# A change to a kernel

A Trainium2 kernel in Tile for eight cores. Each change is traced through the code before it is run; then its result is given, and at the end why.

## The inputs

From the reference program:

~~~python
kernel_name = 'mk_metaformer_d1_conv_nchw2048_r4_c02cf1'
_drawn_inputs = setup_float32
def setup_float32(seed: int=0):
    np.random.seed(seed)
    _w = jnp.asarray
    def _rec_inputs():
        import jax
        import jax.numpy as jnp
        _gk = jax.random.key(0)
        x = -0.0002221 + 1 * jax.random.normal(jax.random.fold_in(_gk, 1), (16, 512, 24, 8), jnp.float32)
        return x
    x = _rec_inputs()
    def _L0_conv_setup():
        import jax, jax.numpy as jnp
        from jax import lax
        import numpy as np
        B, C, H, W = (16, 512, 24, 8)
        CR = C // 8
        key = jax.random.key(0)
        k1, k2, k3, k4 = jax.random.split(key, 4)
        x = jax.random.normal(k1, (B, C, H, W), dtype=jnp.float32)
        fc1_w = jax.random.normal(k2, (CR, C), dtype=jnp.float32) * (1.0 / np.sqrt(C))
        fc2_w = jax.random.normal(k3, (C, CR), dtype=jnp.float32) * (1.0 / np.sqrt(CR))
        sa_w = jax.random.normal(k4, (1, 2, 7, 7), dtype=jnp.float32) * 0.1
        return {'x': x, 'fc1_w': fc1_w, 'fc2_w': fc2_w, 'sa_w': sa_w}
    _L0_conv_all = _L0_conv_setup()
    _L0_conv_in = {k: v for k, v in _L0_conv_all.items() if k in ('fc1_w', 'fc2_w', 'sa_w')}
    del _L0_conv_all
    def _L0_ffn_setup():
        import jax, jax.numpy as jnp
        import numpy as np
        EPS = 1e-05
        def _bitlinear(x, w):
            rms = jax.lax.rsqrt(jnp.maximum(jnp.mean(w * w), EPS))
            w_quant = jnp.clip(jnp.round(w * rms), -1.0, 1.0) / rms
            w_quant = jax.lax.stop_gradient(w_quant - w) + w
            scale = 127.0 / jnp.maximum(jnp.max(jnp.abs(x), axis=-1, keepdims=True), EPS)
            x_quant = jnp.clip(jnp.round(x * scale), -128.0, 127.0) / scale
            x_quant = jax.lax.stop_gradient(x_quant - x) + x
            return jnp.einsum('bsd,fd->bsf', x_quant, w_quant)
        key = jax.random.key(0)
        k1, k2, k3 = jax.random.split(key, 3)
        n_embd, d_ff = (512, 2048)
        B, S = (4, 512)
        x = jax.random.normal(k1, (B, S, n_embd), dtype=jnp.float32)
        w1 = jax.random.normal(k2, (d_ff, n_embd), dtype=jnp.float32) * 0.02
        w2 = jax.random.normal(k3, (n_embd, d_ff), dtype=jnp.float32) * 0.02
        return {'x': x, 'w1': w1, 'w2': w2}
    _L0_ffn_all = _L0_ffn_setup()
    _L0_ffn_in = {k: v for k, v in _L0_ffn_all.items() if k in ('w1', 'w2')}
    del _L0_ffn_all
    return {'x': x, 'L0_conv_fc1_w': _L0_conv_in['fc1_w'], 'L0_conv_fc2_w': _L0_conv_in['fc2_w'], 'L0_conv_sa_w': _L0_conv_in['sa_w'], 'L0_ffn_w1': _L0_ffn_in['w1'], 'L0_ffn_w2': _L0_ffn_in['w2']}
def setup_float32(seed=0):
    import zlib
    import numpy as np
    out = dict(_drawn_inputs(seed))
    spreads = {}
    factors = {}
    for name, (base, spread) in spreads.items():
        noise = np.random.default_rng([zlib.crc32(name.encode()), seed]).standard_normal(out[name].shape)
        drawn = base * np.exp(spread * noise) if base else spread * noise
        out[name] = jnp.asarray(drawn.astype(out[name].dtype))
    for name, factor in factors.items():
        out[name] = (out[name] * factor).astype(out[name].dtype)
    return out
def setup_inputs():
    return {k: jnp.asarray(v).astype(jnp.bfloat16) for k, v in setup_float32(0).items()}
~~~

## The kernel

This version passes the check below.

~~~python
import concourse.bass as bass
from concourse import mybir
from concourse.masks import make_identity
F32 = mybir.dt.float32
BF = mybir.dt.bfloat16
FP16 = mybir.dt.float16
ALU = mybir.AluOpType
ACT = mybir.ActivationFunctionType
AX = mybir.AxisListType
MAGIC = 1536.0
MESH = ("core_a", "core_b", "hbm")
PIECES = {0: [(0, 0, 128), (1, 0, 64)], 1: [(1, 64, 128), (2, 0, 128)]}
def input_shard_spec():
    return {
        "x": (MESH, None, None, None),
        "L0_ffn_w1": (MESH, None),
        "L0_ffn_w2": (None, MESH),
    }
def kernel(tc, ins, outs):
    nc = tc.nc
    x, fc1, fc2, saw = ins["x"], ins["L0_conv_fc1_w"], ins["L0_conv_fc2_w"], ins["L0_conv_sa_w"]
    w1, w2 = ins["L0_ffn_w1"], ins["L0_ffn_w2"]
    out = outs[0]
    V, S, T, G, SY = nc.vector, nc.scalar, nc.tensor, nc.gpsimd, nc.sync
    with (
        tc.sbuf_pool(name="const", bufs=1) as cp,
        tc.tile_pool(name="dram", bufs=1, space=bass.MemoryType.DRAM) as dp,
        tc.psum_pool(name="ps", bufs=1) as pp,
    ):
        def psA(shape, dt, name):
            return pp.tile(shape, dt, tag="A", bufs=4, name=name)
        def psT(shape, dt, name):
            return pp.tile(shape, dt, tag="T", bufs=2, name=name)
        def psB(shape, dt, name):
            return pp.tile(shape, dt, tag="B", bufs=1, name=name)
        def psM(shape, dt, name):
            return pp.tile(shape, dt, tag="M", bufs=1, name=name)
        def sb(shape, dt, name, bufs=None, tag=None):
            return cp.tile(shape, dt, name=name, tag=tag or name, bufs=bufs or 1)
        sumall = sb([1, 8, 2], F32, "sumall")
        w1all = sb([128, 8, 4, 256], BF, "w1all")
        w2all = sb([128, 8, 2, 512], BF, "w2all")
        gath = [sb([128, 8, 4, 192], BF, f"gath{b}") for b in range(2)]
        xs = sb([128, 4, 384], BF, "xs")
        xv = x.rearrange("b (p j) h w -> p b j (h w)", j=4)
        w1r = sb([128, 2, 512], BF, "w1r")
        w2r = sb([128, 4, 256], BF, "w2r")
        fc1r = sb([64, 512], BF, "fc1r")
        fc2r = sb([128, 4, 64], BF, "fc2r")
        sar = sb([1, 98], BF, "sar")
        SY.dma_start(out=xs[:, :, 0:192], in_=xv[:, 0])
        S.dma_start(out=w1r[:], in_=w1.rearrange("(i p) c -> p i c", i=2))
        SY.dma_start(out=xs[:, :, 192:384], in_=xv[:, 1])
        S.dma_start(out=w2r[:], in_=w2.rearrange("(p j) f -> p j f", j=4))
        SY.dma_start(out=sar[:], in_=saw.rearrange("a c h w -> a (c h w)"))
        SY.dma_start(out=fc1r[:], in_=fc1[:, :])
        SY.dma_start(out=fc2r[:], in_=fc2.rearrange("(p j) r -> p j r", j=4))
        idf = sb([128, 128], F32, "idf")
        make_identity(nc, idf[:])
        idb = sb([128, 128], BF, "idb")
        V.tensor_copy(idb[:], idf[:])
        idh = sb([128, 128], FP16, "idh")
        V.tensor_copy(idh[:], idf[:])
        rev = sb([96, 96], BF, "rev")
        G.memset(rev[:], 0.0)
        G.affine_select(out=rev[:], in_=rev[:], compare_op=ALU.not_equal, fill=1.0,
                        base=-95, pattern=[[1, 96]], channel_multiplier=1)
        ones = sb([128, 128], F32, "ones")
        V.memset(ones[:], 1.0)
        sel = sb([128, 3, 2], BF, "sel")
        V.memset(sel[:], 0.0)
        V.memset(sel[:, 0, 0:1], 1.0)
        V.memset(sel[0:64, 1, 0:1], 1.0)
        V.memset(sel[64:128, 1, 1:2], 1.0)
        V.memset(sel[:, 2, 1:2], 1.0)
        nhalf = sb([128, 1], F32, "nhalf")
        V.memset(nhalf[:], -0.5)
        phalf = sb([128, 2], F32, "phalf")
        V.memset(phalf[:], 0.5)
        NP = 47 * 15
        pad = sb([1, 2, 47, 15], BF, "pad")
        V.memset(pad[:], 0.0)
        sav = sar[:].rearrange("o (c h w) -> o c h w", c=2, h=7)
        for ch, scl in ((0, 1.0 / 1024.0), (1, 0.5)):
            V.tensor_scalar(out=pad[:, ch, 20:27, 4:11], in0=sav[:, ch], scalar1=scl, scalar2=None, op0=ALU.mult)
        pd = dp.tile([1, 2 * NP], BF, name="pd")
        SY.dma_start(out=pd[:], in_=pad[:].rearrange("o c a b -> o (c a b)"))
        thalf = []
        for hf in range(2):
            t = sb([96, 2, 360], BF, f"thalf{hf}")
            for ch in range(2):
                src = pd[0:1, 0:1].copy()
                src = bass.AP(tensor=src.tensor, offset=src.offset + ch * NP + hf * 12 * 15,
                              ap=[[15, 12], [1, 8], [1, 353]])
                SY.dma_start(out=t[:, ch, 0:353], in_=src)
            tcmp = sb([96, 2, 24, 8], BF, f"tcmp{hf}")
            G.tensor_copy(tcmp[:], t[:].rearrange("p c (h w) -> p c h w", w=15)[:, :, :, 0:8])
            thalf.append(tcmp[:].rearrange("p c h w -> p c (h w)"))
        tz = {}
        for name, b, prow, t0, nt, c0 in (("A", 0, 0, 0, 128, 0), ("B", 0, 0, 128, 64, 0),
                                          ("C", 1, 64, 0, 64, 64), ("D", 1, 0, 64, 128, 64)):
            tt = sb([128, 2, 256], BF, f"tz{name}")
            G.memset(tt[:], 0.0)
            pt = psT([128, 2, 192], BF, "tzp")
            for ch in range(2):
                for hf in range(2):
                    T.matmul(
                        pt[prow:prow + nt, ch, 96 * (1 - hf):96 * (1 - hf) + 96],
                        lhsT=thalf[hf][:, ch, t0:t0 + nt],
                        rhs=rev[:], is_transpose=True)
            V.tensor_copy(tt[prow:prow + nt, :, c0:c0 + 192], pt[prow:prow + nt, :, :])
            tz[name] = tt
        pt = psT([128, 4, 64], BF, "fc1p")
        for j in range(4):
            T.transpose(pt[:, j, :], fc1r[:, j:512:4], idb[0:64, 0:64])
        fc1T = sb([128, 4, 64], BF, "fc1T")
        S.copy(fc1T[:], pt[:])
        pt = psT([64, 4, 128], BF, "fc2p")
        for j in range(4):
            T.transpose(pt[:, j, :], fc2r[:, j, :], idb[:])
        fc2T = sb([64, 512], BF, "fc2T")
        S.copy(fc2T[:], pt[:].rearrange("p j c -> p (j c)"))
        cc_cm = tc.collective(
            replica_groups=[list(range(8))],
            shared_outs=[sumall[:], w1all[:], w2all[:], gath[0][:], gath[1][:]], sems=5)
        cc = cc_cm.__enter__()
        ssum = sb([128, 2], F32, "ssum")
        sq = sb([128, 1024], BF, "sq", bufs=2)
        S.activation(sq[:], w1r[:].rearrange("p i c -> p (i c)"), ACT.Square, accum_out=ssum[:, 0:1])
        sq = sb([128, 1024], BF, "sq", bufs=2)
        S.activation(sq[:], w2r[:].rearrange("p i c -> p (i c)"), ACT.Square, accum_out=ssum[:, 1:2])
        pm = psM([1, 2], F32, "pm_sum")
        T.matmul(pm[:], lhsT=ones[:, 0:1], rhs=ssum[:], start=True, stop=True)
        mysum = sb([1, 2], F32, "mysum")
        V.tensor_copy(mysum[:], pm[:])
        inc = cc.remote_dma_broadcast_einops(sumall[:], mysum[:], remote_sem=cc.sems[0], repeat="R p f -> S p R f")
        cc.wait_inc(cc.sems[0], inc, acquire=[sumall[:]])
        w1t = sb([128, 4, 256], BF, "w1t")
        pt = psT([128, 4, 256], BF, "w1p")
        for j in range(4):
            for i in range(2):
                T.transpose(pt[:, j, i * 128:(i + 1) * 128], w1r[:, i, j:512:4], idb[:])
        S.copy(w1t[:], pt[:])
        w2t = sb([128, 2, 512], BF, "w2t")
        pt = psT([128, 2, 512], BF, "w2p")
        for j in range(4):
            for i in range(2):
                T.transpose(pt[:, i, j * 128:(j + 1) * 128], w2r[:, j, i * 128:(i + 1) * 128], idb[:])
        S.copy(w2t[:], pt[:])
        pm = psM([128, 16], F32, "pm_bc")
        T.matmul(pm[:], lhsT=ones[0:1, :], rhs=sumall[:].rearrange("o r k -> o (r k)"), start=True, stop=True)
        gg = sb([128, 2], F32, "gg")
        V.tensor_reduce(gg[:], pm[:].rearrange("p (r k) -> p k r", k=2), axis=AX.X, op=ALU.add)
        V.tensor_scalar(out=gg[:], in0=gg[:], scalar1=1.0 / (2048 * 512), scalar2=1e-5, op0=ALU.mult, op1=ALU.max)
        gs = sb([128, 2], F32, "gs")
        G.tensor_tensor(out=gs[:], in0=gg[:], in1=phalf[:], op=ALU.pow)
        th = sb([128, 2, 2], F32, "th")
        V.tensor_scalar(out=th[:, 0, :], in0=gs[:], scalar1=0.5, scalar2=None, op0=ALU.mult)
        V.tensor_scalar(out=th[:, 1, :], in0=gs[:], scalar1=-0.5, scalar2=None, op0=ALU.mult)
        wq = []
        for k, (wt, allt, pat) in enumerate(((w1t, w1all, "R p j f -> S p R j f"), (w2t, w2all, "R p j f -> S p R j f"))):
            sh = list(wt.shape)
            pos = sb(sh, BF, f"wpos{k}")
            neg = sb(sh, BF, f"wneg{k}")
            q = sb(sh, BF, f"wq{k}")
            V.tensor_scalar(out=pos[:], in0=wt[:], scalar1=th[:, 0, k:k + 1], scalar2=None, op0=ALU.is_gt)
            V.tensor_scalar(out=neg[:], in0=wt[:], scalar1=th[:, 1, k:k + 1], scalar2=None, op0=ALU.is_lt)
            V.tensor_tensor(out=q[:], in0=pos[:], in1=neg[:], op=ALU.subtract)
            fl = allt[:].rearrange("p r a b -> p r (a b)")
            inc = cc.remote_dma_broadcast_einops(fl, q[:].rearrange("p a b -> p (a b)"),
                                                 remote_sem=cc.sems[1 + k], repeat="R p f -> S p R f")
            cc.wait_inc(cc.sems[1 + k], inc, acquire=[allt[:]])
        xt, xn = [], []
        pT = [pp.tile([128, 2, 384], BF, tag="A", bufs=4, name=f"xnT{h}") for h in range(2)]
        for c in range(3):
            px = psT([128, 512], BF, "xp")
            for j in range(4):
                T.transpose(px[:, j * 128:(j + 1) * 128], xs[:, j, c * 128:(c + 1) * 128], idb[:])
            xtc = sb([128, 512], BF, f"xt{c}")
            S.copy(xtc[:], px[:])
            st = sb([128, 6], F32, f"st{c}")
            V.bn_stats(st[:], px[:])
            mv = sb([128, 2], F32, f"mv{c}")
            V.bn_aggr(mv[:], st[:])
            V.tensor_scalar(out=mv[:, 1:2], in0=mv[:, 1:2], scalar1=1e-6, scalar2=None, op0=ALU.add)
            rs = sb([128, 1], F32, f"rs{c}")
            G.tensor_tensor(out=rs[:], in0=mv[:, 1:2], in1=nhalf[:], op=ALU.pow)
            xnc = sb([128, 512], BF, f"xn{c}")
            V.tensor_scalar(out=xnc[:], in0=xtc[:], scalar1=mv[:, 0:1], scalar2=rs[:], op0=ALU.subtract, op1=ALU.mult)
            for j in range(4):
                T.transpose(pT[j // 2][:, j % 2, c * 128:(c + 1) * 128], xnc[:, j * 128:(j + 1) * 128], idb[:])
            xt.append(xtc)
            xn.append(xnc)
        x1 = [sb([128, 512], BF, f"x1_{c}") for c in range(3)]
        y2 = [sb([128, 512], BF, f"y2_{c}") for c in range(3)]
        ssb = [sb([128, 2], BF, f"ssb{c}") for c in range(3)]
        for b in range(2):
            pool = sb([128, 4, 2], BF, f"pool{b}")
            pv = psM([128, 4], F32, "pm_avg")
            cs = [c for c, _, _ in PIECES[b]]
            for j in range(4):
                for n, c in enumerate(cs):
                    T.matmul(pv[:, j:j + 1], lhsT=xn[c][:, j * 128:(j + 1) * 128], rhs=sel[:, c, b:b + 1],
                             start=(n == 0), stop=(n == len(cs) - 1))
            S.mul(pool[:, :, 0], pv[:], 1.0 / 192.0)
            for h in range(2):
                V.tensor_reduce(pool[:, 2 * h:2 * h + 2, 1], pT[h][:, :, b * 192:(b + 1) * 192], axis=AX.X, op=ALU.max)
            ph = psM([64, 2], F32, "pm_h")
            for j in range(4):
                T.matmul(ph[:], lhsT=fc1T[:, j, :], rhs=pool[:, j, :], start=(j == 0), stop=(j == 3))
            hr = sb([64, 2], F32, f"hr{b}")
            V.tensor_scalar(out=hr[:], in0=ph[:], scalar1=0.0, scalar2=None, op0=ALU.max)
            hb = sb([64, 128], BF, f"hb{b}")
            V.tensor_scalar(out=hb[:], in0=ones[0:64, :], scalar1=hr[:, 0:1], scalar2=hr[:, 1:2], op0=ALU.mult, op1=ALU.add)
            pc = psA([128, 512], F32, "pca")
            T.matmul(pc[:], lhsT=hb[:], rhs=fc2T[:], start=True, stop=True)
            tca = sb([128, 512], BF, f"tca{b}")
            S.activation(tca[:], pc[:], ACT.Tanh, scale=0.5)
            acc = sb([128, 2], F32, f"acc{b}")
            for n, (c, p0, p1) in enumerate(PIECES[b]):
                V.scalar_tensor_tensor(out=y2[c][p0:p1, :], in0=tca[p0:p1, :], scalar=1.0, in1=xn[c][p0:p1, :],
                                       op0=ALU.add, op1=ALU.mult, accum_out=acc[p0:p1, n:n + 1])
                V.tensor_copy(ssb[c][p0:p1, 0:1], acc[p0:p1, n:n + 1])
                V.tensor_reduce(ssb[c][p0:p1, 1:2], y2[c][p0:p1, :], axis=AX.X, op=ALU.max)
            pg = psM([128, 2], F32, "pm_g")
            for n in range(2):
                k = 0
                for tn, (c, p0, p1) in zip("AB" if b == 0 else "CD", PIECES[b]):
                    for ch in range(2):
                        T.matmul(pg[:, n:n + 1], lhsT=tz[tn][p0:p1, ch, n * 128:(n + 1) * 128],
                                 rhs=ssb[c][p0:p1, ch:ch + 1], start=(k == 0), stop=(k == 3))
                        k += 1
            tg = sb([128, 2], F32, f"tg{b}")
            S.activation(tg[:], pg[:], ACT.Tanh, scale=0.5)
            V.tensor_scalar(out=tg[:], in0=tg[:], scalar1=0.25, scalar2=0.25, op0=ALU.mult, op1=ALU.add)
            for n, (c, p0, p1) in enumerate(PIECES[b]):
                V.scalar_tensor_tensor(out=x1[c][p0:p1, :], in0=y2[c][p0:p1, :], scalar=tg[p0:p1, n:n + 1],
                                       in1=xt[c][p0:p1, :], op0=ALU.mult, op1=ALU.add)
        w1v = w1all[:].rearrange("p r j f -> p j r f")
        oT = [sb([128, 4, 192], BF, f"oT{b}") for b in range(2)]
        for c in range(3):
            st = sb([128, 6], F32, f"st2{c}")
            V.bn_stats(st[:], x1[c][:])
            mv = sb([128, 2], F32, f"mv2{c}")
            V.bn_aggr(mv[:], st[:])
            V.tensor_scalar(out=mv[:, 1:2], in0=mv[:, 1:2], scalar1=1e-5, scalar2=None, op0=ALU.add)
            rs = sb([128, 1], F32, f"rs2{c}")
            G.tensor_tensor(out=rs[:], in0=mv[:, 1:2], in1=nhalf[:], op=ALU.pow)
            xc = sb([128, 512], BF, f"xc{c}")
            V.tensor_scalar(out=xc[:], in0=x1[c][:], scalar1=mv[:, 0:1], scalar2=None, op0=ALU.subtract)
            am = sb([128, 4], F32, f"am{c}")
            V.tensor_reduce(am[:, 0:1], xc[:], axis=AX.X, op=ALU.max, apply_absolute_value=True)
            V.tensor_scalar(out=am[:, 1:2], in0=am[:, 0:1], scalar1=rs[:], scalar2=1e-5, op0=ALU.mult, op1=ALU.max)
            V.reciprocal(am[:, 2:3], am[:, 1:2])
            V.tensor_scalar(out=am[:, 3:4], in0=am[:, 2:3], scalar1=rs[:], scalar2=127.0, op0=ALU.mult, op1=ALU.mult)
            q1 = sb([128, 512], FP16, f"q1{c}")
            V.tensor_scalar(out=q1[:], in0=xc[:], scalar1=am[:, 3:4], scalar2=MAGIC, op0=ALU.mult, op1=ALU.add)
            k1 = sb([128, 1], F32, f"k1{c}")
            V.tensor_scalar(out=k1[:], in0=am[:, 1:2], scalar1=gs[:, 0:1], scalar2=1.0 / 127.0, op0=ALU.mult, op1=ALU.mult)
            pq = psT([128, 4, 128], FP16, "q1p")
            for j in range(4):
                T.transpose(pq[:, j, :], q1[:, j * 128:(j + 1) * 128], idh[:])
            q1T = sb([128, 4, 128], BF, f"q1T{c}")
            V.tensor_scalar(out=q1T[:], in0=pq[:], scalar1=-MAGIC, scalar2=None, op0=ALU.add)
            h = sb([128, 2048], BF, f"h{c}")
            hm = sb([128, 8], F32, f"hm{c}")
            for n in range(4):
                pa = psA([128, 512], F32, "pa")
                for j in range(4):
                    T.matmul(pa[:], lhsT=q1T[:, j, :], rhs=w1v[:, j, 2 * n:2 * n + 2, :], start=(j == 0), stop=(j == 3))
                S.activation(h[:, n * 512:(n + 1) * 512], pa[:], ACT.Gelu, scale=k1[:])
                V.tensor_reduce(hm[:, n:n + 1], h[:, n * 512:(n + 1) * 512], axis=AX.X, op=ALU.max, apply_absolute_value=True)
            V.tensor_reduce(hm[:, 4:5], hm[:, 0:4], axis=AX.X, op=ALU.max)
            V.tensor_scalar(out=hm[:, 5:6], in0=hm[:, 4:5], scalar1=1e-5, scalar2=1.0 / 127.0, op0=ALU.max, op1=ALU.mult)
            V.reciprocal(hm[:, 6:7], hm[:, 5:6])
            V.tensor_scalar(out=hm[:, 7:8], in0=hm[:, 5:6], scalar1=gs[:, 1:2], scalar2=None, op0=ALU.mult)
            q2 = sb([128, 2048], FP16, f"q2{c}")
            V.tensor_scalar(out=q2[:], in0=h[:], scalar1=hm[:, 6:7], scalar2=MAGIC, op0=ALU.mult, op1=ALU.add)
            q2T = sb([128, 16, 128], BF, f"q2T{c}")
            for hf in range(2):
                pq = psT([128, 8, 128], FP16, "q2p")
                for k in range(8):
                    T.transpose(pq[:, k, :], q2[:, (hf * 8 + k) * 128:(hf * 8 + k + 1) * 128], idh[:])
                if hf == 0:
                    S.activation(q2T[:, 0:8, :], pq[:], ACT.Copy, bias=-MAGIC)
                else:
                    V.tensor_scalar(out=q2T[:, 8:16, :], in0=pq[:], scalar1=-MAGIC, scalar2=None, op0=ALU.add)
            po = psB([128, 512], F32, "po")
            for k in range(16):
                T.matmul(po[:], lhsT=q2T[:, k, :], rhs=w2all[:, k // 2, k % 2, :], start=(k == 0), stop=(k == 15))
            o = sb([128, 512], BF, f"o{c}")
            V.scalar_tensor_tensor(out=o[:], in0=po[:], scalar=hm[:, 7:8], in1=x1[c][:], op0=ALU.mult, op1=ALU.add)
            pq = psT([128, 4, 128], BF, "op")
            for j in range(4):
                T.transpose(pq[:, j, :], o[:, j * 128:(j + 1) * 128], idb[:])
            if c == 0:
                S.copy(oT[0][:, :, 0:128], pq[:])
            elif c == 1:
                S.copy(oT[0][:, :, 128:192], pq[:, :, 0:64])
                S.copy(oT[1][:, :, 0:64], pq[:, :, 64:128])
            else:
                S.copy(oT[1][:, :, 64:192], pq[:])
            if c >= 1:
                b = c - 1
                inc = cc.remote_dma_broadcast_einops(
                    gath[b][:].rearrange("p r j t -> p r (j t)"), oT[b][:].rearrange("p j t -> p (j t)"),
                    remote_sem=cc.sems[3 + b], repeat="R p f -> S p R f")
                cc.wait_inc(cc.sems[3 + b], inc, acquire=[gath[b][:]])
        cc_cm.__exit__(None, None, None)
        ov = out.rearrange("(r b) (p j) h w -> b p r (j h w)", b=2, j=4)
        for b in range(2):
            SY.dma_start(out=ov[b], in_=gath[b][:].rearrange("p r j t -> p r (j t)"))
~~~

## The check

Each version is built for the chip and then run in the instruction-level simulator with its race detector on. The run must end, and the outputs must be finite and agree with the reference within bounds. A version can fail by a data race, a semaphore race, a deadlock, NaN or inf, wrong values, a read of memory that it has not written, or a refusal by the build. The simulator fills memory that was never written with NaN and refuses most reads of bytes that still belong to an earlier tile. Tile gives a tile its slot at its first write; tiles of one tag take their slots in the order in which the code first writes them, while other ready work may be reordered; a deadlock over slots is found when the kernel is built. The race detector takes semaphore waits and drains, with what follows from them, as order. Queue order serves between TensorE's matmuls and transposes, except in the row-tile case below; on another engine it does not order a compute instruction's write after an earlier compute instruction's read, whatever the distance. It also counts as data races, when nothing orders them, two engines on one PSUM bank and 32-partition quadrant, reads included; two matmuls from different row tiles of one tiling mode into one bank and quadrant; and two Pool instructions in which different Q7 cores both read or both write the same 16 partitions, the cores being counted from each operand's start partition. A wait on an engine's compute instruction covers its earlier compute instructions. Most reads of SBUF or PSUM bytes last written under another tensor's name are refused, padding included.

## Change 1, to the kernel above

~~~diff
--- before.py
+++ after.py
@@ -1,5 +1,10 @@
 import concourse.bass as bass
 from concourse import mybir
+from concourse.libnrt import (
+    PhysicalAddress,
+    get_dma_mask_from_physical,
+    logical_to_physical_core_id,
+)
 from concourse.masks import make_identity
 F32 = mybir.dt.float32
 BF = mybir.dt.bfloat16
@@ -35,26 +40,38 @@
             return pp.tile(shape, dt, tag="B", bufs=1, name=name)
         def psM(shape, dt, name):
             return pp.tile(shape, dt, tag="M", bufs=1, name=name)
-        def sb(shape, dt, name, bufs=None, tag=None):
-            return cp.tile(shape, dt, name=name, tag=tag or name, bufs=bufs or 1)
+        def sb(shape, dt, name):
+            return cp.tile(shape, dt, name=name, tag=name, bufs=1)
         sumall = sb([1, 8, 2], F32, "sumall")
         w1all = sb([128, 8, 4, 256], BF, "w1all")
         w2all = sb([128, 8, 2, 512], BF, "w2all")
-        gath = [sb([128, 8, 4, 192], BF, f"gath{b}") for b in range(2)]
-        xs = sb([128, 4, 384], BF, "xs")
+        gath = [sb([128, 8, 768], BF, "gath0"), sb([128, 8, 384], BF, "gath1a"), sb([128, 8, 384], BF, "gath1b")]
+        xs = sb([128, 2, 4, 192], BF, "xs")
         xv = x.rearrange("b (p j) h w -> p b j (h w)", j=4)
         w1r = sb([128, 2, 512], BF, "w1r")
         w2r = sb([128, 4, 256], BF, "w2r")
         fc1r = sb([64, 512], BF, "fc1r")
         fc2r = sb([128, 4, 64], BF, "fc2r")
-        sar = sb([1, 98], BF, "sar")
-        SY.dma_start(out=xs[:, :, 0:192], in_=xv[:, 0])
+        pad = sb([94, 15], BF, "pad")
+        V.memset(pad[:], 0.0)
         S.dma_start(out=w1r[:], in_=w1.rearrange("(i p) c -> p i c", i=2))
-        SY.dma_start(out=xs[:, :, 192:384], in_=xv[:, 1])
-        S.dma_start(out=w2r[:], in_=w2.rearrange("(p j) f -> p j f", j=4))
-        SY.dma_start(out=sar[:], in_=saw.rearrange("a c h w -> a (c h w)"))
-        SY.dma_start(out=fc1r[:], in_=fc1[:, :])
+        SY.dma_start(out=w2r[:], in_=w2.rearrange("(p j) f -> p j f", j=4))
+        S.dma_start(out=xs[:, 0], in_=xv[:, 0])
+        SY.dma_start(out=xs[:, 1], in_=xv[:, 1])
+        for ch in range(2):
+            G.dma_start(out=pad[ch * 47 + 20:ch * 47 + 27, 4:11], in_=saw[0, ch])
+        S.dma_start(out=fc1r[:], in_=fc1[:, :])
         SY.dma_start(out=fc2r[:], in_=fc2.rearrange("(p j) r -> p j r", j=4))
+        cc_cm = tc.collective(
+            replica_groups=[list(range(8))],
+            shared_outs=[sumall[:], w1all[:], w2all[:], *[g[:] for g in gath]], sems=6)
+        cc = cc_cm.__enter__()
+        ones = sb([128, 128], F32, "ones")
+        V.memset(ones[:], 1.0)
+        nhalf = sb([128, 1], F32, "nhalf")
+        V.memset(nhalf[:], -0.5)
+        phalf = sb([128, 2], F32, "phalf")
+        V.memset(phalf[:], 0.5)
         idf = sb([128, 128], F32, "idf")
         make_identity(nc, idf[:])
         idb = sb([128, 128], BF, "idb")
@@ -65,76 +82,53 @@
         G.memset(rev[:], 0.0)
         G.affine_select(out=rev[:], in_=rev[:], compare_op=ALU.not_equal, fill=1.0,
                         base=-95, pattern=[[1, 96]], channel_multiplier=1)
-        ones = sb([128, 128], F32, "ones")
-        V.memset(ones[:], 1.0)
         sel = sb([128, 3, 2], BF, "sel")
         V.memset(sel[:], 0.0)
         V.memset(sel[:, 0, 0:1], 1.0)
         V.memset(sel[0:64, 1, 0:1], 1.0)
         V.memset(sel[64:128, 1, 1:2], 1.0)
         V.memset(sel[:, 2, 1:2], 1.0)
-        nhalf = sb([128, 1], F32, "nhalf")
-        V.memset(nhalf[:], -0.5)
-        phalf = sb([128, 2], F32, "phalf")
-        V.memset(phalf[:], 0.5)
-        NP = 47 * 15
-        pad = sb([1, 2, 47, 15], BF, "pad")
-        V.memset(pad[:], 0.0)
-        sav = sar[:].rearrange("o (c h w) -> o c h w", c=2, h=7)
-        for ch, scl in ((0, 1.0 / 1024.0), (1, 0.5)):
-            V.tensor_scalar(out=pad[:, ch, 20:27, 4:11], in0=sav[:, ch], scalar1=scl, scalar2=None, op0=ALU.mult)
-        pd = dp.tile([1, 2 * NP], BF, name="pd")
-        SY.dma_start(out=pd[:], in_=pad[:].rearrange("o c a b -> o (c a b)"))
-        thalf = []
-        for hf in range(2):
-            t = sb([96, 2, 360], BF, f"thalf{hf}")
-            for ch in range(2):
-                src = pd[0:1, 0:1].copy()
-                src = bass.AP(tensor=src.tensor, offset=src.offset + ch * NP + hf * 12 * 15,
-                              ap=[[15, 12], [1, 8], [1, 353]])
-                SY.dma_start(out=t[:, ch, 0:353], in_=src)
-            tcmp = sb([96, 2, 24, 8], BF, f"tcmp{hf}")
-            G.tensor_copy(tcmp[:], t[:].rearrange("p c (h w) -> p c h w", w=15)[:, :, :, 0:8])
-            thalf.append(tcmp[:].rearrange("p c h w -> p c (h w)"))
-        tz = {}
-        for name, b, prow, t0, nt, c0 in (("A", 0, 0, 0, 128, 0), ("B", 0, 0, 128, 64, 0),
-                                          ("C", 1, 64, 0, 64, 64), ("D", 1, 0, 64, 128, 64)):
-            tt = sb([128, 2, 256], BF, f"tz{name}")
-            G.memset(tt[:], 0.0)
-            pt = psT([128, 2, 192], BF, "tzp")
-            for ch in range(2):
-                for hf in range(2):
-                    T.matmul(
-                        pt[prow:prow + nt, ch, 96 * (1 - hf):96 * (1 - hf) + 96],
-                        lhsT=thalf[hf][:, ch, t0:t0 + nt],
-                        rhs=rev[:], is_transpose=True)
-            V.tensor_copy(tt[prow:prow + nt, :, c0:c0 + 192], pt[prow:prow + nt, :, :])
-            tz[name] = tt
-        pt = psT([128, 4, 64], BF, "fc1p")
-        for j in range(4):
-            T.transpose(pt[:, j, :], fc1r[:, j:512:4], idb[0:64, 0:64])
-        fc1T = sb([128, 4, 64], BF, "fc1T")
-        S.copy(fc1T[:], pt[:])
-        pt = psT([64, 4, 128], BF, "fc2p")
-        for j in range(4):
-            T.transpose(pt[:, j, :], fc2r[:, j, :], idb[:])
-        fc2T = sb([64, 512], BF, "fc2T")
-        S.copy(fc2T[:], pt[:].rearrange("p j c -> p (j c)"))
-        cc_cm = tc.collective(
-            replica_groups=[list(range(8))],
-            shared_outs=[sumall[:], w1all[:], w2all[:], gath[0][:], gath[1][:]], sems=5)
-        cc = cc_cm.__enter__()
         ssum = sb([128, 2], F32, "ssum")
-        sq = sb([128, 1024], BF, "sq", bufs=2)
+        sq = sb([128, 1024], BF, "sq")
         S.activation(sq[:], w1r[:].rearrange("p i c -> p (i c)"), ACT.Square, accum_out=ssum[:, 0:1])
-        sq = sb([128, 1024], BF, "sq", bufs=2)
-        S.activation(sq[:], w2r[:].rearrange("p i c -> p (i c)"), ACT.Square, accum_out=ssum[:, 1:2])
+        sq2 = sb([128, 1024], BF, "sq2")
+        w2f = w2r[:].rearrange("p i c -> p (i c)")
+        V.scalar_tensor_tensor(out=sq2[:], in0=w2f, scalar=1.0, in1=w2f, op0=ALU.mult, op1=ALU.mult,
+                               accum_out=ssum[:, 1:2])
         pm = psM([1, 2], F32, "pm_sum")
         T.matmul(pm[:], lhsT=ones[:, 0:1], rhs=ssum[:], start=True, stop=True)
         mysum = sb([1, 2], F32, "mysum")
         V.tensor_copy(mysum[:], pm[:])
         inc = cc.remote_dma_broadcast_einops(sumall[:], mysum[:], remote_sem=cc.sems[0], repeat="R p f -> S p R f")
         cc.wait_inc(cc.sems[0], inc, acquire=[sumall[:]])
+        def tok_views(c):
+            if c == 0:
+                return [(slice(0, 128), xs[:, 0, :, 0:128])]
+            if c == 2:
+                return [(slice(0, 128), xs[:, 1, :, 64:192])]
+            return [(slice(0, 64), xs[:, 0, :, 128:192]), (slice(64, 128), xs[:, 1, :, 0:64])]
+        xt, xn = [], []
+        pT = [pp.tile([128, 2, 384], BF, tag="A", bufs=4, name=f"xnT{h}") for h in range(2)]
+        for c in range(3):
+            px = psT([128, 512], BF, "xp")
+            for j in range(4):
+                for psl, v in tok_views(c):
+                    T.transpose(px[psl, j * 128:(j + 1) * 128], v[:, j, :], idb[:])
+            st = sb([128, 6], F32, f"st{c}")
+            V.bn_stats(st[:], px[:])
+            xtc = sb([128, 512], BF, f"xt{c}")
+            S.copy(xtc[:], px[:])
+            mv = sb([128, 2], F32, f"mv{c}")
+            V.bn_aggr(mv[:], st[:])
+            V.tensor_scalar(out=mv[:, 1:2], in0=mv[:, 1:2], scalar1=1e-6, scalar2=None, op0=ALU.add)
+            rs = sb([128, 1], F32, f"rs{c}")
+            G.tensor_tensor(out=rs[:], in0=mv[:, 1:2], in1=nhalf[:], op=ALU.pow)
+            xnc = sb([128, 512], BF, f"xn{c}")
+            V.tensor_scalar(out=xnc[:], in0=xtc[:], scalar1=mv[:, 0:1], scalar2=rs[:], op0=ALU.subtract, op1=ALU.mult)
+            for j in range(4):
+                T.transpose(pT[j // 2][:, j % 2, c * 128:(c + 1) * 128], xnc[:, j * 128:(j + 1) * 128], idb[:])
+            xt.append(xtc)
+            xn.append(xnc)
         w1t = sb([128, 4, 256], BF, "w1t")
         pt = psT([128, 4, 256], BF, "w1p")
         for j in range(4):
@@ -157,8 +151,7 @@
         th = sb([128, 2, 2], F32, "th")
         V.tensor_scalar(out=th[:, 0, :], in0=gs[:], scalar1=0.5, scalar2=None, op0=ALU.mult)
         V.tensor_scalar(out=th[:, 1, :], in0=gs[:], scalar1=-0.5, scalar2=None, op0=ALU.mult)
-        wq = []
-        for k, (wt, allt, pat) in enumerate(((w1t, w1all, "R p j f -> S p R j f"), (w2t, w2all, "R p j f -> S p R j f"))):
+        def ternary(k, wt, allt):
             sh = list(wt.shape)
             pos = sb(sh, BF, f"wpos{k}")
             neg = sb(sh, BF, f"wneg{k}")
@@ -170,31 +163,50 @@
             inc = cc.remote_dma_broadcast_einops(fl, q[:].rearrange("p a b -> p (a b)"),
                                                  remote_sem=cc.sems[1 + k], repeat="R p f -> S p R f")
             cc.wait_inc(cc.sems[1 + k], inc, acquire=[allt[:]])
-        xt, xn = [], []
-        pT = [pp.tile([128, 2, 384], BF, tag="A", bufs=4, name=f"xnT{h}") for h in range(2)]
-        for c in range(3):
-            px = psT([128, 512], BF, "xp")
-            for j in range(4):
-                T.transpose(px[:, j * 128:(j + 1) * 128], xs[:, j, c * 128:(c + 1) * 128], idb[:])
-            xtc = sb([128, 512], BF, f"xt{c}")
-            S.copy(xtc[:], px[:])
-            st = sb([128, 6], F32, f"st{c}")
-            V.bn_stats(st[:], px[:])
-            mv = sb([128, 2], F32, f"mv{c}")
-            V.bn_aggr(mv[:], st[:])
-            V.tensor_scalar(out=mv[:, 1:2], in0=mv[:, 1:2], scalar1=1e-6, scalar2=None, op0=ALU.add)
-            rs = sb([128, 1], F32, f"rs{c}")
-            G.tensor_tensor(out=rs[:], in0=mv[:, 1:2], in1=nhalf[:], op=ALU.pow)
-            xnc = sb([128, 512], BF, f"xn{c}")
-            V.tensor_scalar(out=xnc[:], in0=xtc[:], scalar1=mv[:, 0:1], scalar2=rs[:], op0=ALU.subtract, op1=ALU.mult)
-            for j in range(4):
-                T.transpose(pT[j // 2][:, j % 2, c * 128:(c + 1) * 128], xnc[:, j * 128:(j + 1) * 128], idb[:])
-            xt.append(xtc)
-            xn.append(xnc)
+        ternary(0, w1t, w1all)
+        pt = psT([128, 4, 64], BF, "fc1p")
+        for j in range(4):
+            T.transpose(pt[:, j, :], fc1r[:, j:512:4], idb[0:64, 0:64])
+        fc1T = sb([128, 4, 64], BF, "fc1T")
+        S.copy(fc1T[:], pt[:])
+        pt = psT([64, 4, 128], BF, "fc2p")
+        for j in range(4):
+            T.transpose(pt[:, j, :], fc2r[:, j, :], idb[:])
+        fc2T = sb([64, 512], BF, "fc2T")
+        S.copy(fc2T[:], pt[:].rearrange("p j c -> p (j c)"))
+        NP = 47 * 15
+        pd = dp.tile([94, 15], BF, name="pd")
+        G.dma_start(out=pd[:], in_=pad[:])
+        thalf = []
+        for hf in range(2):
+            t = sb([96, 2, 360], BF, f"thalf{hf}")
+            for ch in range(2):
+                src = pd[0:1, 0:1]
+                src = bass.AP(tensor=src.tensor, offset=src.offset + ch * NP + hf * 12 * 15,
+                              ap=[[15, 12], [1, 8], [1, 353]])
+                SY.dma_start(out=t[:, ch, 0:353], in_=src)
+            tcmp = sb([96, 2, 24, 8], BF, f"tcmp{hf}")
+            G.tensor_copy(tcmp[:], t[:].rearrange("p c (h w) -> p c h w", w=15)[:, :, :, 0:8])
+            thalf.append(tcmp[:].rearrange("p c h w -> p c (h w)"))
+        tz = {}
+        for name, b, prow, t0, nt, c0 in (("A", 0, 0, 0, 128, 0), ("B", 0, 0, 128, 64, 0),
+                                          ("C", 1, 64, 0, 64, 64), ("D", 1, 0, 64, 128, 64)):
+            tt = sb([128, 2, 256], BF, f"tz{name}")
+            V.memset(tt[:, :, 192 * (1 - b):192 * (1 - b) + 64], 0.0)
+            pt = psT([128, 2, 192], BF, "tzp")
+            for ch in range(2):
+                for hf in range(2):
+                    T.matmul(
+                        pt[prow:prow + nt, ch, 96 * (1 - hf):96 * (1 - hf) + 96],
+                        lhsT=thalf[hf][:, ch, t0:t0 + nt], rhs=rev[:], is_transpose=True)
+            S.copy(tt[prow:prow + nt, :, c0:c0 + 192], pt[prow:prow + nt, :, :])
+            tz[name] = tt
         x1 = [sb([128, 512], BF, f"x1_{c}") for c in range(3)]
-        y2 = [sb([128, 512], BF, f"y2_{c}") for c in range(3)]
-        ssb = [sb([128, 2], BF, f"ssb{c}") for c in range(3)]
-        for b in range(2):
+        xsum = [sb([128, 1], F32, f"xsum{c}") for c in range(3)]
+        yy = [sb([128, 512], BF, f"yy_{c}") for c in range(3)]
+        xnT = sb([128, 4, 384], BF, "xnT")
+        def attention(b):
+            bs = slice(b * 192, (b + 1) * 192)
             pool = sb([128, 4, 2], BF, f"pool{b}")
             pv = psM([128, 4], F32, "pm_avg")
             cs = [c for c, _, _ in PIECES[b]]
@@ -204,7 +216,9 @@
                              start=(n == 0), stop=(n == len(cs) - 1))
             S.mul(pool[:, :, 0], pv[:], 1.0 / 192.0)
             for h in range(2):
-                V.tensor_reduce(pool[:, 2 * h:2 * h + 2, 1], pT[h][:, :, b * 192:(b + 1) * 192], axis=AX.X, op=ALU.max)
+                V.tensor_reduce(pool[:, 2 * h:2 * h + 2, 1], pT[h][:, :, bs], axis=AX.X, op=ALU.max)
+            for h in range(2):
+                S.copy(xnT[:, 2 * h:2 * h + 2, bs], pT[h][:, :, bs])
             ph = psM([64, 2], F32, "pm_h")
             for j in range(4):
                 T.matmul(ph[:], lhsT=fc1T[:, j, :], rhs=pool[:, j, :], start=(j == 0), stop=(j == 3))
@@ -216,40 +230,59 @@
             T.matmul(pc[:], lhsT=hb[:], rhs=fc2T[:], start=True, stop=True)
             tca = sb([128, 512], BF, f"tca{b}")
             S.activation(tca[:], pc[:], ACT.Tanh, scale=0.5)
-            acc = sb([128, 2], F32, f"acc{b}")
+            V.tensor_scalar(out=tca[:], in0=tca[:], scalar1=1.0, scalar2=None, op0=ALU.add)
+            pk = psM([128, 4], F32, "pm_col")
+            for j in range(4):
+                T.matmul(pk[:, j:j + 1], lhsT=fc2T[:, j * 128:(j + 1) * 128], rhs=hb[:, 0:1], start=True, stop=True)
+            cak = sb([128, 4], BF, f"cak{b}")
+            S.activation(cak[:], pk[:], ACT.Tanh, scale=0.5)
+            cak2 = sb([128, 4], BF, f"cak2{b}")
+            V.tensor_scalar(out=cak2[:], in0=cak[:], scalar1=0.5, scalar2=0.5, op0=ALU.mult, op1=ALU.add)
+            psv = psM([128, 2], F32, "pm_sv")
+            ssb = sb([128, 2, 2], BF, f"ssb{b}")
+            if b == 0:
+                cols = [(0, 0, 128), (1, 128, 192)]
+            else:
+                cols = [(0, 128, 256), (1, 256, 384)]
+            for n, k0, k1_ in cols:
+                for j in range(4):
+                    T.matmul(psv[0:k1_ - k0, n:n + 1], lhsT=xnT[:, j, k0:k1_], rhs=cak2[:, j:j + 1], start=(j == 0), stop=(j == 3))
+            for n, k0, k1_ in cols:
+                S.mul(ssb[0:k1_ - k0, 0, n:n + 1], psv[0:k1_ - k0, n:n + 1], 1.0 / 512.0)
             for n, (c, p0, p1) in enumerate(PIECES[b]):
-                V.scalar_tensor_tensor(out=y2[c][p0:p1, :], in0=tca[p0:p1, :], scalar=1.0, in1=xn[c][p0:p1, :],
-                                       op0=ALU.add, op1=ALU.mult, accum_out=acc[p0:p1, n:n + 1])
-                V.tensor_copy(ssb[c][p0:p1, 0:1], acc[p0:p1, n:n + 1])
-                V.tensor_reduce(ssb[c][p0:p1, 1:2], y2[c][p0:p1, :], axis=AX.X, op=ALU.max)
+                V.tensor_tensor_reduce(out=yy[c][p0:p1, :], in0=tca[p0:p1, :], in1=xn[c][p0:p1, :], scale=0.5,
+                                       scalar=-3.0e38, op0=ALU.mult, op1=ALU.max,
+                                       accum_out=ssb[p0:p1, 1, n:n + 1])
             pg = psM([128, 2], F32, "pm_g")
             for n in range(2):
                 k = 0
-                for tn, (c, p0, p1) in zip("AB" if b == 0 else "CD", PIECES[b]):
+                for pn, (tn, (c, p0, p1)) in enumerate(zip("AB" if b == 0 else "CD", PIECES[b])):
                     for ch in range(2):
                         T.matmul(pg[:, n:n + 1], lhsT=tz[tn][p0:p1, ch, n * 128:(n + 1) * 128],
-                                 rhs=ssb[c][p0:p1, ch:ch + 1], start=(k == 0), stop=(k == 3))
+                                 rhs=ssb[p0:p1, ch, pn:pn + 1], start=(k == 0), stop=(k == 3))
                         k += 1
             tg = sb([128, 2], F32, f"tg{b}")
             S.activation(tg[:], pg[:], ACT.Tanh, scale=0.5)
-            V.tensor_scalar(out=tg[:], in0=tg[:], scalar1=0.25, scalar2=0.25, op0=ALU.mult, op1=ALU.add)
+            V.tensor_scalar(out=tg[:], in0=tg[:], scalar1=0.5, scalar2=0.5, op0=ALU.mult, op1=ALU.add)
             for n, (c, p0, p1) in enumerate(PIECES[b]):
-                V.scalar_tensor_tensor(out=x1[c][p0:p1, :], in0=y2[c][p0:p1, :], scalar=tg[p0:p1, n:n + 1],
-                                       in1=xt[c][p0:p1, :], op0=ALU.mult, op1=ALU.add)
+                V.scalar_tensor_tensor(out=x1[c][p0:p1, :], in0=yy[c][p0:p1, :], scalar=tg[p0:p1, n:n + 1],
+                                       in1=xt[c][p0:p1, :], op0=ALU.mult, op1=ALU.add, accum_out=xsum[c][p0:p1, :])
         w1v = w1all[:].rearrange("p r j f -> p j r f")
         oT = [sb([128, 4, 192], BF, f"oT{b}") for b in range(2)]
-        for c in range(3):
-            st = sb([128, 6], F32, f"st2{c}")
-            V.bn_stats(st[:], x1[c][:])
-            mv = sb([128, 2], F32, f"mv2{c}")
-            V.bn_aggr(mv[:], st[:])
-            V.tensor_scalar(out=mv[:, 1:2], in0=mv[:, 1:2], scalar1=1e-5, scalar2=None, op0=ALU.add)
-            rs = sb([128, 1], F32, f"rs2{c}")
-            G.tensor_tensor(out=rs[:], in0=mv[:, 1:2], in1=nhalf[:], op=ALU.pow)
+        q1T, q2T, hm = [None] * 3, [None] * 3, [None] * 3
+        def norm2(c):
+            mn = sb([128, 1], F32, f"mn{c}")
+            V.tensor_scalar(out=mn[:], in0=xsum[c][:], scalar1=1.0 / 512.0, scalar2=None, op0=ALU.mult)
             xc = sb([128, 512], BF, f"xc{c}")
-            V.tensor_scalar(out=xc[:], in0=x1[c][:], scalar1=mv[:, 0:1], scalar2=None, op0=ALU.subtract)
+            V.tensor_scalar(out=xc[:], in0=x1[c][:], scalar1=mn[:], scalar2=None, op0=ALU.subtract)
+            sqc = sb([128, 512], BF, f"sqc{c}")
+            vs = sb([128, 2], F32, f"vs{c}")
+            S.activation(sqc[:], xc[:], ACT.Square, accum_out=vs[:, 0:1])
             am = sb([128, 4], F32, f"am{c}")
             V.tensor_reduce(am[:, 0:1], xc[:], axis=AX.X, op=ALU.max, apply_absolute_value=True)
+            V.tensor_scalar(out=vs[:, 1:2], in0=vs[:, 0:1], scalar1=1.0 / 512.0, scalar2=1e-5, op0=ALU.mult, op1=ALU.add)
+            rs = sb([128, 1], F32, f"rs2{c}")
+            G.tensor_tensor(out=rs[:], in0=vs[:, 1:2], in1=nhalf[:], op=ALU.pow)
             V.tensor_scalar(out=am[:, 1:2], in0=am[:, 0:1], scalar1=rs[:], scalar2=1e-5, op0=ALU.mult, op1=ALU.max)
             V.reciprocal(am[:, 2:3], am[:, 1:2])
             V.tensor_scalar(out=am[:, 3:4], in0=am[:, 2:3], scalar1=rs[:], scalar2=127.0, op0=ALU.mult, op1=ALU.mult)
@@ -260,53 +293,98 @@
             pq = psT([128, 4, 128], FP16, "q1p")
             for j in range(4):
                 T.transpose(pq[:, j, :], q1[:, j * 128:(j + 1) * 128], idh[:])
-            q1T = sb([128, 4, 128], BF, f"q1T{c}")
-            V.tensor_scalar(out=q1T[:], in0=pq[:], scalar1=-MAGIC, scalar2=None, op0=ALU.add)
+            t = sb([128, 4, 128], BF, f"q1T{c}")
+            S.activation(t[:], pq[:], ACT.Copy, bias=-MAGIC)
+            q1T[c] = (t, k1)
+        def mm1(c):
+            t, k1 = q1T[c]
             h = sb([128, 2048], BF, f"h{c}")
-            hm = sb([128, 8], F32, f"hm{c}")
+            hm[c] = sb([128, 8], F32, f"hm{c}")
+            m = hm[c]
             for n in range(4):
                 pa = psA([128, 512], F32, "pa")
                 for j in range(4):
-                    T.matmul(pa[:], lhsT=q1T[:, j, :], rhs=w1v[:, j, 2 * n:2 * n + 2, :], start=(j == 0), stop=(j == 3))
+                    T.matmul(pa[:], lhsT=t[:, j, :], rhs=w1v[:, j, 2 * n:2 * n + 2, :], start=(j == 0), stop=(j == 3))
                 S.activation(h[:, n * 512:(n + 1) * 512], pa[:], ACT.Gelu, scale=k1[:])
-                V.tensor_reduce(hm[:, n:n + 1], h[:, n * 512:(n + 1) * 512], axis=AX.X, op=ALU.max, apply_absolute_value=True)
-            V.tensor_reduce(hm[:, 4:5], hm[:, 0:4], axis=AX.X, op=ALU.max)
-            V.tensor_scalar(out=hm[:, 5:6], in0=hm[:, 4:5], scalar1=1e-5, scalar2=1.0 / 127.0, op0=ALU.max, op1=ALU.mult)
-            V.reciprocal(hm[:, 6:7], hm[:, 5:6])
-            V.tensor_scalar(out=hm[:, 7:8], in0=hm[:, 5:6], scalar1=gs[:, 1:2], scalar2=None, op0=ALU.mult)
+                V.tensor_reduce(m[:, n:n + 1], h[:, n * 512:(n + 1) * 512], axis=AX.X, op=ALU.max, apply_absolute_value=True)
+            V.tensor_reduce(m[:, 4:5], m[:, 0:4], axis=AX.X, op=ALU.max)
+            V.tensor_scalar(out=m[:, 5:6], in0=m[:, 4:5], scalar1=1e-5, scalar2=1.0 / 127.0, op0=ALU.max, op1=ALU.mult)
+            V.reciprocal(m[:, 6:7], m[:, 5:6])
+            V.tensor_scalar(out=m[:, 7:8], in0=m[:, 5:6], scalar1=gs[:, 1:2], scalar2=None, op0=ALU.mult)
             q2 = sb([128, 2048], FP16, f"q2{c}")
-            V.tensor_scalar(out=q2[:], in0=h[:], scalar1=hm[:, 6:7], scalar2=MAGIC, op0=ALU.mult, op1=ALU.add)
-            q2T = sb([128, 16, 128], BF, f"q2T{c}")
+            for hf in range(2):
+                hs = slice(hf * 1024, (hf + 1) * 1024)
+                V.tensor_scalar(out=q2[:, hs], in0=h[:, hs], scalar1=m[:, 6:7], scalar2=MAGIC, op0=ALU.mult, op1=ALU.add)
+            t2 = sb([128, 16, 128], BF, f"q2T{c}")
             for hf in range(2):
                 pq = psT([128, 8, 128], FP16, "q2p")
                 for k in range(8):
                     T.transpose(pq[:, k, :], q2[:, (hf * 8 + k) * 128:(hf * 8 + k + 1) * 128], idh[:])
                 if hf == 0:
-                    S.activation(q2T[:, 0:8, :], pq[:], ACT.Copy, bias=-MAGIC)
+                    S.activation(t2[:, 0:8, :], pq[:], ACT.Copy, bias=-MAGIC)
                 else:
-                    V.tensor_scalar(out=q2T[:, 8:16, :], in0=pq[:], scalar1=-MAGIC, scalar2=None, op0=ALU.add)
-            po = psB([128, 512], F32, "po")
-            for k in range(16):
-                T.matmul(po[:], lhsT=q2T[:, k, :], rhs=w2all[:, k // 2, k % 2, :], start=(k == 0), stop=(k == 15))
+                    V.tensor_scalar(out=t2[:, 8:16, :], in0=pq[:], scalar1=-MAGIC, scalar2=None, op0=ALU.add)
+            q2T[c] = t2
+        def send(k, src, sem):
+            ov = out.rearrange("(r b) (p j) h w -> b p r (j h w)", b=2, j=4)
+            if k == 0:
+                dst = ov[0]
+            else:
+                dst = ov[1][:, :, (k - 1) * 384:k * 384]
+            for arm in tc.SwitchCoreId([mybir.EngineType.Pool, mybir.EngineType.SP], n=256):
+                node = arm.node_id_4
+                rank = arm.logical % 8
+                home = arm.logical - rank
+                phys = [logical_to_physical_core_id(home + r, node, trn_type="TRN2") for r in range(8)]
+                masks = [get_dma_mask_from_physical(p, phys[0]) for p in phys]
+                if rank == 0:
+                    cc.wait_entry_barrier(synchronizes=[gath[k][:]])
+                    total = sum(bin(m).count("1") for m in masks[1:])
+                    cc.wait_inc(sem, total, acquire=[gath[k][:]])
+                    SY.dma_start(out=dst[:, 0, :], in_=src)
+                    SY.dma_start(out=dst[:, 1:8, :], in_=gath[k][:, 1:8, :])
+                else:
+                    pa = PhysicalAddress.from_phys(phys[0], node_id=node)
+                    cc.remote_dma(gath[k][:, rank, :], src, remote_sem=sem, pid=pa.pnc, routing_id=pa.rid,
+                                  dma_engine_mask=masks[rank])
+        def mm2(c):
             o = sb([128, 512], BF, f"o{c}")
-            V.scalar_tensor_tensor(out=o[:], in0=po[:], scalar=hm[:, 7:8], in1=x1[c][:], op0=ALU.mult, op1=ALU.add)
-            pq = psT([128, 4, 128], BF, "op")
-            for j in range(4):
-                T.transpose(pq[:, j, :], o[:, j * 128:(j + 1) * 128], idb[:])
-            if c == 0:
-                S.copy(oT[0][:, :, 0:128], pq[:])
-            elif c == 1:
-                S.copy(oT[0][:, :, 128:192], pq[:, :, 0:64])
-                S.copy(oT[1][:, :, 0:64], pq[:, :, 64:128])
-            else:
-                S.copy(oT[1][:, :, 64:192], pq[:])
-            if c >= 1:
-                b = c - 1
-                inc = cc.remote_dma_broadcast_einops(
-                    gath[b][:].rearrange("p r j t -> p r (j t)"), oT[b][:].rearrange("p j t -> p (j t)"),
-                    remote_sem=cc.sems[3 + b], repeat="R p f -> S p R f")
-                cc.wait_inc(cc.sems[3 + b], inc, acquire=[gath[b][:]])
+            for hf in range(2):
+                cs_ = slice(hf * 256, (hf + 1) * 256)
+                if c < 2:
+                    if hf:
+                        continue
+                    cs_ = slice(0, 512)
+                w = cs_.stop - cs_.start
+                po = (psB if hf == 0 else psM)([128, w], F32, "po")
+                for k in range(16):
+                    T.matmul(po[:], lhsT=q2T[c][:, k, :], rhs=w2all[:, k // 2, k % 2, cs_], start=(k == 0), stop=(k == 15))
+                V.scalar_tensor_tensor(out=o[:, cs_], in0=po[:], scalar=hm[c][:, 7:8], in1=x1[c][:, cs_], op0=ALU.mult, op1=ALU.add)
+                nj = w // 128
+                j0 = cs_.start // 128
+                pq = psT([128, nj, 128], BF, "op")
+                for j in range(nj):
+                    T.transpose(pq[:, j, :], o[:, (j0 + j) * 128:(j0 + j + 1) * 128], idb[:])
+                js = slice(j0, j0 + nj)
+                if c == 0:
+                    S.copy(oT[0][:, :, 0:128], pq[:])
+                elif c == 1:
+                    S.copy(oT[0][:, :, 128:192], pq[:, :, 0:64])
+                    S.copy(oT[1][:, :, 0:64], pq[:, :, 64:128])
+                    send(0, oT[0][:].rearrange("p j t -> p (j t)"), cc.sems[3])
+                else:
+                    S.copy(oT[1][:, js, 64:192], pq[:])
+                    send(1 + hf, oT[1][:, js, :].rearrange("p j t -> p (j t)"), cc.sems[4 + hf])
+        attention(0)
+        norm2(0)
+        ternary(1, w2t, w2all)
+        mm1(0)
+        attention(1)
+        norm2(1)
+        mm1(1)
+        mm2(0)
+        norm2(2)
+        mm1(2)
+        mm2(1)
+        mm2(2)
         cc_cm.__exit__(None, None, None)
-        ov = out.rearrange("(r b) (p j) h w -> b p r (j h w)", b=2, j=4)
-        for b in range(2):
-            SY.dma_start(out=ov[b], in_=gath[b][:].rearrange("p r j t -> p r (j t)"))
~~~

### Trace

1. Hunks in order.
 - Imports of core-id and mask helpers.
 - `sb` loses bufs and tag. `gath` becomes three tiles (768, 384, 384). `xs` becomes `[128, 2, 4, 192]`. `pad` becomes `[94, 15]`, filled by two Pool DMAs. The collective is entered earlier with `sems=6`.
 - The `w2r` square sum moves to Vector. The token norm moves ahead of the weight transposes, using `tok_views`.
 - `ternary` becomes a function. The fc1/fc2 and `tz` preparations move later. `tz` clears only 64 columns.
 - Attention gains `xnT`, `pm_col` and `pm_sv`, and uses `tensor_tensor_reduce`. `xsum` replaces the second `bn_stats`.
 - The FFN is split into `norm2`, `mm1` and `mm2`. `send` replaces the two broadcasts and the final output DMAs.

2. Is the spatial filter still right? Rows 20..26 and 67..73 of `pad` are filled after `V.memset(pad[:], 0.0)`, and the overlap is tracked. `pd` `[94, 15]` is linear with channel 1 at 47·15 = 705 = `NP`. The last element read is 705+180+165+7+352 = 1409, inside 1410. `t` columns 353..359 stay unwritten, but the compaction reads at most 23·15+7 = 352.

3. The 1/1024 and 0.5 scales have left `pad`. Old channel 0 was sum((tanh+1)·xn)/1024, the mean of sigmoid·xn. Now `cak2` is 0.5·tanh+0.5, `psv` sums over 512 channels, and `S.mul(..., 1.0 / 512.0)` gives the same mean. Channel 1: `tca` has 1 added and `scale=0.5` makes `yy` = sigmoid·xn, whose maximum is taken. The final gate goes from 0.25/0.25 on doubled `y2` to 0.5/0.5 on `yy`. The values agree.

4. `tz` zeroing: for b=0 the memset covers columns 192..255 and the copy 0..191; for b=1, 0..63 and 64..255. The copy fills only partitions `prow:prow+nt`: A 0..127, B 0..63, C 64..127, D 0..127. The matmul reads `tz[tn][p0:p1]` with exactly those ranges, so unwritten partitions are never read.

5. Transposes for c=1: two inputs of `[128, 64]` give `[64, 128]` at partitions 0 and 64. Both contract over all 128 rows, so they differ in column tile, not row tile. Each writes 128 contiguous bf16 elements, whole 4-byte words. Channel order is j·128+p throughout, since `xs`, `fc1r` and `fc2r` all use channel 4p+j.

6. `psv` columns. b=0: tokens 0..127 go to rows 0..127 of column 0, and tokens 128..191 to rows 0..63 of column 1. b=1: tokens 128..255 go to rows 0..127, of which PIECES uses 64..127, and tokens 256..383 to column 1. Is `xnT[:, :, 128:192]` written before the b=1 read? `attention(0)` copies columns 0..191, so it is. Each group ends before the next `start`; the Trainium skill's PSUM page says `first_mm` clears bits and not data, so column 0 survives column 1's start. The reads cover only written rows: column 1 for b=0 is read at 0..63.

7. `ssb` writes: channel 0 by Scalar on whole ranges, channel 1 by Vector on `p0:p1`. The `pg` matmuls read `ssb[p0:p1, ch, pn]`, all written. The maximum goes to a bf16 accumulator; it is a max rather than a sum, so no precision is lost over rounding the maximum. The inputs `tca[p0:p1]` and `xn[c][p0:p1]` share a start quadrant.

8. Statistics: `xsum[c][p0:p1]` is filled by both pieces of c=1 before `norm2(1)`, which follows `attention(1)`. `norm2(0)` needs only c=0, complete after `attention(0)`. The sum accumulation matches the earlier use of `accum_out` as a row sum. The variance is taken from centred `xc` over 512 plus 1e-5, which is equivalent.

9. PSUM slots: A 4 + T 2 + B 1 + M 1 = 8 banks. Tag A first writes: pT0, pT1, pca(0), four `pa`, pca(1), then more. The two pT tiles live until `attention(1)`; the other two slots rotate among `pca` and `pa`, each freed by its Tanh or by its Gelu. `mm1(0)` needs `w1all` and `q1T`, neither of which depends on pca(1), so no cycle forms. Tag M with one slot: avg, h, col, sv and g each have a reader that does not need the next M tile, and the last `po` comes after all of them. In tag T each tile's reader precedes any need for the third one.

10. Two engines on one bank: `px` is read by `bn_stats` and `S.copy`, and pT by Vector, Scalar and PE. Tile serializes same-bank accesses within a tensor, so these are ordered.

11. SBUF: `gath` stays 24 KiB, `w1all` and `w2all` 32 KiB together, and the three FFN token groups about 51 KiB. Additions such as `xnT` (3 KiB) and `sqc` (3 KiB) leave a wide margin.

12. `send`: semaphores 3, 4 and 5 lie within `sems=6`, one per `send` call, so no two `send` calls share a count. For k=1 and 2 the destination columns are 0..383 and 384..767, matching j 0..1 and 2..3. Rank 0 writes its own row from `src` and rows 1..7 from `gath[k][:, 1:8, :]`; row 0 of `gath` is never read. Are arrivals ordered before the output DMA? `cc.wait_inc(sem, total, acquire=[gath[k][:]])` expects the sum of mask populations of ranks 1..7, and each sender uses `masks[rank]` from the same list. How many increments one remote DMA posts is not in the printed lines; the numbers are at least mutually consistent.

13. Does `oT[1]` get overwritten during a send? `send(1)` reads j 0..1 and the next copy writes j 2..3, so the bytes are disjoint. Can the arms hang? The peers' arm holds no `cc.wait_inc`, and rank 0 waits only for peers' sends. `gath` is not reused, so no arrival lands on live data. Sender readiness inside `cc.remote_dma` is not visible, but each peer's later work needs `sumall` from rank 0, which is obtained inside the same collective.

14. Only rank 0 now writes `out`. Which core's copy is compared is not in the printed lines; `out` has no shard entry, and the design plainly assumes the first core's copy.

15. No printed line gives a fault. The riskiest new access is rank 0's output DMA of remotely written `gath`, closed by the `wait_inc` with `acquire`. The residual risk lies in that count and in the one-core output. The forecast is a pass.

Verdict before the run: it passes the check (chance of passing: 69 in 100).

### Result

The version passed the check.

## Why change 1 passed

A near version read memory that it had not written, or went out of bounds:

~~~text
concourse.bass_interp.WorkerFailure: Worker process crashed during simulation: 1 (exit code 1), 2 (exit code 1), 3 (exit code 1), 5 (exit code 1), 6 (exit code 1), 7 (exit code 1), 8 (exit code 1)
Worker 1 raised RuntimeError: Attempt to read data for sbuf tensor xnT_336 (id: 72) accessed memory that's partially uninitialized
(The other workers' errors are in this exception's `raised`, and on stderr.)
~~~

From that version to this one:

~~~diff
--- before.py
+++ after.py
@@ -242,11 +242,12 @@
             ssb = sb([128, 2, 2], BF, f"ssb{b}")
             if b == 0:
-                cols = [(0, 0, 128), (1, 128, 256)]
+                cols = [(0, 0, 128), (1, 128, 192)]
             else:
                 cols = [(0, 128, 256), (1, 256, 384)]
             for n, k0, k1_ in cols:
                 for j in range(4):
-                    T.matmul(psv[:, n:n + 1], lhsT=xnT[:, j, k0:k1_], rhs=cak2[:, j:j + 1], start=(j == 0), stop=(j == 3))
-            S.mul(ssb[:, 0, :], psv[:], 1.0 / 512.0)
+                    T.matmul(psv[0:k1_ - k0, n:n + 1], lhsT=xnT[:, j, k0:k1_], rhs=cak2[:, j:j + 1], start=(j == 0), stop=(j == 3))
+            for n, k0, k1_ in cols:
+                S.mul(ssb[0:k1_ - k0, 0, n:n + 1], psv[0:k1_ - k0, n:n + 1], 1.0 / 512.0)
             for n, (c, p0, p1) in enumerate(PIECES[b]):
                 V.tensor_tensor_reduce(out=yy[c][p0:p1, :], in0=tca[p0:p1, :], in1=xn[c][p0:p1, :], scale=0.5,
~~~

The near version broke at the read of `xnT`, which is filled one image at a time. In `attention(b)`, `S.copy(xnT[:, 2 * h:2 * h + 2, bs], pT[h][:, :, bs])` writes only `bs`: columns 0..191 for b=0, then 192..383 for b=1. The middle token group, columns 128..255, straddles both.

The near version read `(1, 128, 256)` in `attention(0)`. Its `lhsT=xnT[:, j, k0:k1_]` therefore took columns 192..255, which only `attention(1)` writes, later in the code. The message says `xnT_336` was "partially uninitialized", which fits: 64 of the 128 columns read were written. It does not name the reading instruction, but the `psv` matmul is the only one in the code that reads `xnT`.

`cols = [(0, 0, 128), (1, 128, 192)]` keeps the read inside the written half. The output then has only 64 rows, so column 1 of `psv` is unwritten on rows 64..127. The slices `psv[0:k1_ - k0, n:n + 1]` in the matmul and in `S.mul` match that, and the `pg` matmul reads `ssb` only on `p0:p1`, 0..63 there. For b=1 both halves are written, so 128..255 is legal.

The deciding rule is the check's: no read of bytes never written. Behaviour of the near version on a chip was not run.

The trace in hindsight. The forecast was right. Step 6 holds the facts that decided it: the copied columns 0..191, the reads of tokens 0..127 and 128..191 in `attention(0)`, and the 64 output rows set against the rows later read.

Step 13 is false in "rank 0 waits only for peers' sends": the rank 0 arm also calls `cc.wait_entry_barrier(synchronizes=[gath[k][:]])`.

Step 10 is false in listing PE among the readers of `pT`: PE writes it with the transposes, only Vector and Scalar read it, and the `psv` matmul reads the SBUF copy `xnT`. The ordering within one tensor still holds.

The result settles, for this check, step 12's open increment count and step 14's open question of an output written by rank 0 alone; both rested on lines not printed.

To carry over. When a buffer is filled in slices per loop trip and a group of columns straddles two slices, check that each trip reads only columns written so far, and that the shorter result narrows the rows of every later read.
